# A change to a kernel

A Trainium2 kernel in Tile for eight cores. Each change is traced through the code before it is run; then its result is given, and at the end why.

## The inputs

From the reference program:

~~~python
kernel_name = 'mk_conv_attn_hybrid_d2_conv_nchw512_r2_f0da52'
~~~

The reference program's inputs, by name, type and shape, before any split over the cores:

~~~text
x: bfloat16 [16, 256, 32, 32]
L0_conv_norm_w: bfloat16 [256]
L0_conv_norm_b: bfloat16 [256]
L0_conv_qkv_w: bfloat16 [768, 256]
L0_conv_qkv_b: bfloat16 [768]
L0_conv_proj_w: bfloat16 [256, 256]
L0_conv_proj_b: bfloat16 [256]
L1_ffn_weight: bfloat16 [256, 256]
L1_ffn_bias: bfloat16 [256]
~~~

## The kernel

This version passes the check below.

~~~python
import concourse.bass as bass
import concourse.tile as tile
from concourse import mybir
from concourse.libnrt import PhysicalAddress, get_dma_mask_from_physical, logical_to_physical_core_id
from concourse.masks import make_identity
F32 = mybir.dt.float32
BF16 = mybir.dt.bfloat16
AF = mybir.ActivationFunctionType
OP = mybir.AluOpType
AX = mybir.AxisListType
ET = mybir.EngineType
N_IMG = 2
T = 1024
NT = 8
CH = 256
CT = CH // 128
NCH = T // CH
VW = 260
HB = 4
def input_shard_spec():
    return {"x": (("core_a", "core_b", "hbm"), None, None, None)}
def kernel(tc, ins, outs):
    nc = tc.nc
    x = ins["x"]
    out = outs[0].rearrange("(r b) (h p) y z -> b h p r (y z)", p=128, b=N_IMG)
    groups = [list(range(8))]
    with (
        tc.sbuf_pool(name="const", bufs=1) as cp,
        tc.sbuf_pool(name="img", bufs=2) as ip,
        tc.sbuf_pool(name="work", bufs=2) as wp,
        tc.sbuf_pool(name="small", bufs=6) as sp,
        tc.psum_pool(name="ps_s", bufs=2) as ps_s,
        tc.psum_pool(name="ps_a", bufs=2) as ps_a,
        tc.psum_pool(name="ps_m", bufs=2) as ps_m,
    ):
        nc.scalar.preload_act_table_set("natural_log_exp_and_others")
        X = [ip.tile([128, 2, T], BF16, name="X") for _ in range(N_IMG)]
        def load_x(b, h, eng):
            eng.dma_start(out=X[b][:, h, :], in_=x[b].rearrange("(h p) y z -> h p (y z)", p=128)[h])
        load_x(0, 0, nc.sync)
        load_x(0, 1, nc.scalar)
        wqkv = cp.tile([128, 6, 256], BF16, name="wqkv")
        nc.sync.dma_start(out=wqkv[:], in_=ins["L0_conv_qkv_w"].rearrange("(k p) c -> p k c", p=128))
        vrow = cp.tile([12, 128], BF16, name="vrow")
        nc.sync.dma_start(out=vrow[0:2, :], in_=ins["L0_conv_norm_w"].rearrange("(k p) -> k p", p=128))
        nc.sync.dma_start(out=vrow[2:4, :], in_=ins["L0_conv_norm_b"].rearrange("(k p) -> k p", p=128))
        nc.sync.dma_start(out=vrow[4:10, :], in_=ins["L0_conv_qkv_b"].rearrange("(k p) -> k p", p=128))
        nc.sync.dma_start(out=vrow[10:12, :], in_=ins["L1_ffn_bias"].rearrange("(k p) -> k p", p=128))
        wproj = cp.tile([128, 2, 256], BF16, name="wproj")
        nc.sync.dma_start(out=wproj[:], in_=ins["L0_conv_proj_w"].rearrange("(k p) c -> p k c", p=128))
        bp_row = cp.tile([1, 256], BF16, name="bp_row")
        nc.sync.dma_start(out=bp_row[:], in_=ins["L0_conv_proj_b"].rearrange("(o c) -> o c", o=1))
        load_x(1, 0, nc.sync)
        load_x(1, 1, nc.sync)
        wffn = cp.tile([128, 2, 256], BF16, name="wffn")
        nc.sync.dma_start(out=wffn[:], in_=ins["L1_ffn_weight"].rearrange("(k p) c -> p k c", p=128))
        ident = cp.tile([128, 128], BF16, name="ident")
        make_identity(nc, ident[:])
        gmat = cp.tile([128, 128], F32, name="gmat")
        nc.gpsimd.memset(gmat[:], 0.0)
        for g in range(4):
            nc.gpsimd.memset(gmat[32 * g:32 * g + 32, 32 * g:32 * g + 32], 1.0 / 32768)
        onesm = cp.tile([128, 128], F32, name="onesm")
        nc.gpsimd.memset(onesm[:], 1.0 / 65536)
        ones_bf = cp.tile([128, 128], BF16, name="ones_bf")
        nc.gpsimd.memset(ones_bf[:], 1.0)
        neg1 = cp.tile([128, 1], F32, name="neg1")
        nc.gpsimd.memset(neg1[:], -1.0)
        V, XT, TN = [], [], []
        for b in range(N_IMG):
            V.append([cp.tile([128, VW], BF16, name=f"V{b}{j}") for j in range(NT)])
            TN.append([cp.tile([128, VW], BF16, name=f"TN{b}{j}") for j in range(NT)])
            XT.append([cp.tile([128, 256], BF16, name=f"XT{b}{j}") for j in range(NT)])
            for j in range(NT):
                nc.gpsimd.memset(V[b][j][:, 256:257], 1.0)
                nc.gpsimd.memset(TN[b][j][:, 256:257], 1.0)
        OB = [[cp.tile([128, 2, CH], BF16, name=f"ob{b}{c}") for c in range(NCH)] for b in range(N_IMG)]
        stage = cp.tile([128, N_IMG, NCH, 7, 2 * CH], BF16, name="stage")
        def load_vecs():
            pv = ps_m.tile([128, 12], BF16, name="m")
            nc.tensor.transpose(pv[:], vrow[:], ident[0:12, 0:12])
            vf = cp.tile([128, 12], F32, name="vf")
            nc.vector.tensor_copy(out=vf[:], in_=pv[:])
            vecs = cp.tile([128, 12], BF16, name="vecs")
            nc.vector.tensor_copy(out=vecs[:], in_=pv[:])
            return vf, vecs
        def weights_attn():
            A = cp.tile([128, 2, 256], BF16, name="A")
            wpT = cp.tile([128, 2, 256], BF16, name="wpT")
            wvp = cp.tile([128, 2, 256], BF16, name="wvp")
            kb = cp.tile([128, 2], F32, name="kb")
            bvb = cp.tile([128, 2, 128], BF16, name="bvb")
            pm = ps_m.tile([128, 2, 256], F32, name="m")
            for hc in range(2):
                for k in range(2):
                    nc.tensor.matmul(pm[:, hc, :], lhsT=wqkv[:, k, hc * 128:hc * 128 + 128],
                                     rhs=wqkv[:, 2 + k, :], start=k == 0, stop=k == 1)
            nc.vector.tensor_copy(out=A[:], in_=pm[:])
            pt = ps_m.tile([128, 2, 256], BF16, name="m")
            for a in range(2):
                for k in range(2):
                    nc.tensor.transpose(pt[:, k, a * 128:a * 128 + 128],
                                        wproj[:, a, k * 128:k * 128 + 128], ident[:])
            nc.scalar.activation(wpT[:], pt[:], AF.Copy)
            pm = ps_m.tile([128, 2, 256], F32, name="m")
            for hc in range(2):
                for k in range(2):
                    nc.tensor.matmul(pm[:, hc, :], lhsT=wqkv[:, 4 + k, hc * 128:hc * 128 + 128],
                                     rhs=wpT[:, k, :], start=k == 0, stop=k == 1)
            nc.scalar.activation(wvp[:], pm[:], AF.Copy)
            pk = ps_m.tile([128, 2], F32, name="m")
            for hc in range(2):
                for k in range(2):
                    nc.tensor.matmul(pk[:, hc:hc + 1], lhsT=wqkv[:, 2 + k, hc * 128:hc * 128 + 128],
                                     rhs=vecs[:, 4 + k:5 + k], start=k == 0, stop=k == 1)
            nc.vector.tensor_copy(out=kb[:], in_=pk[:])
            for k in range(2):
                nc.vector.tensor_scalar(bvb[:, k, :], ones_bf[:], vf[:, 8 + k:9 + k], None, OP.mult)
            return A, wpT, wvp, kb, bvb
        def weights_ffn():
            tot = cp.tile([128, 2], F32, name="tot")
            nc.vector.tensor_reduce(out=tot[:, 0:1], in_=wffn[:], axis=AX.XY, op=OP.add)
            nc.vector.tensor_reduce(out=tot[:, 1:2], in_=wffn[:], axis=AX.XY, op=OP.add,
                                    apply_absolute_value=True)
            pm = ps_m.tile([128, 2], F32, name="m")
            nc.tensor.matmul(pm[:], lhsT=onesm[:], rhs=tot[:], start=True, stop=True)
            mg = cp.tile([128, 2], F32, name="mg")
            nc.vector.tensor_copy(out=mg[:], in_=pm[:])
            gt = wp.tile([128, 2, 256], BF16, name="z")
            lt = wp.tile([128, 2, 256], BF16, name="z")
            sg = cp.tile([128, 2, 256], BF16, name="sg")
            nc.vector.tensor_scalar(gt[:], wffn[:], mg[:, 0:1], 0.0, OP.subtract, OP.is_gt)
            nc.vector.tensor_scalar(lt[:], wffn[:], mg[:, 0:1], 0.0, OP.subtract, OP.is_lt)
            nc.vector.tensor_tensor(sg[:], gt[:], lt[:], OP.subtract)
            g7 = cp.tile([128, 1], F32, name="g7")
            nc.vector.tensor_scalar(g7[:], mg[:, 1:2], 7.0, None, OP.mult)
            qb = cp.tile([128, 2], F32, name="qb")
            nc.vector.tensor_scalar(qb[:], vf[:, 10:12], 7.0, 192.0, OP.mult, OP.add)
            return sg, g7, qb
        def gn_sums(b, split):
            me = sp.tile([128, 2, 2], F32, name="gme")
            if split:
                junk = wp.tile([128, T], BF16, name="sq")
                nc.scalar.activation(junk[:], X[b][:, 1, :], AF.Copy, accum_out=me[:, 0, 1:2])
                nc.scalar.activation(junk[:], X[b][:, 1, :], AF.Square, accum_out=me[:, 1, 1:2])
            nh = 1 if split else 2
            for h in range(nh):
                st = sp.tile([128, 2, 6], F32, name="gst")
                for n in range(2):
                    nc.vector.bn_stats(out=st[:, n, :], in_=X[b][:, h, n * 512:n * 512 + 512])
                mv = sp.tile([128, 2], F32, name="gmv")
                nc.vector.bn_aggr(out=mv[:], in_=st[:])
                nc.vector.tensor_scalar(me[:, 0, h:h + 1], mv[:, 0:1], 1024.0, None, OP.mult)
                sq = sp.tile([128, 1], F32, name="gsq")
                nc.vector.scalar_tensor_tensor(sq[:], mv[:, 0:1], mv[:, 0:1], mv[:, 1:2], OP.mult, OP.add)
                nc.vector.tensor_scalar(me[:, 1, h:h + 1], sq[:], 1024.0, None, OP.mult)
            return me
        def gn_coef(me):
            nw, nb = vf[:, 0:2], vf[:, 2:4]
            pg = ps_m.tile([128, 4], F32, name="m")
            nc.tensor.matmul(pg[:], lhsT=gmat[:], rhs=me[:].rearrange("p a h -> p (a h)"), start=True, stop=True)
            gm = sp.tile([128, 4], F32, name="ggm")
            nc.vector.tensor_copy(out=gm[:], in_=pg[:])
            va = sp.tile([128, 2], F32, name="gva")
            nc.vector.tensor_tensor(va[:], gm[:, 0:2], gm[:, 0:2], OP.mult)
            nc.vector.tensor_tensor(va[:], gm[:, 2:4], va[:], OP.subtract)
            nc.vector.tensor_scalar(va[:], va[:], 0.0, 1e-5, OP.max, OP.add)
            rs = sp.tile([128, 2], F32, name="grs")
            nc.scalar.activation(rs[:], va[:], AF.Ln)
            nc.scalar.activation(rs[:], rs[:], AF.Exp, scale=-0.5)
            s = ip.tile([128, 2], F32, name="gs")
            nc.vector.tensor_tensor(s[:], rs[:], nw, OP.mult)
            t = ip.tile([128, 2], F32, name="gt_")
            nc.vector.tensor_tensor(t[:], gm[:, 0:2], s[:], OP.mult)
            nc.vector.tensor_tensor(t[:], nb, t[:], OP.subtract)
            return s, t
        def transpose_x(b, eng):
            for j in range(0, NT, 2):
                pt = ps_a.tile([128, 2, 2, 128], BF16, name="a")
                for q in range(2):
                    for h in range(2):
                        nc.tensor.transpose(pt[:, q, h, :], X[b][:, h, (j + q) * 128:(j + q) * 128 + 128], ident[:])
                for q in range(2):
                    o = XT[b][j + q][:]
                    i = pt[:, q].rearrange("p h t -> p (h t)")
                    if eng is nc.scalar:
                        nc.scalar.activation(o, i, AF.Copy)
                    else:
                        nc.vector.tensor_copy(out=o, in_=i)
        class Image:
            pass
        def attn1_init(im, W, s, t):
            A, wpT, wvp, kb, bvb = W
            b = im.b
            im.As = ip.tile([128, 2, 256], BF16, name="As")
            im.Wv = ip.tile([128, 2, 256], BF16, name="Wv")
            tb = ip.tile([128, 2], BF16, name="gtb")
            im.gb = ip.tile([128, 2], F32, name="gb")
            im.s = s
            for h in range(2):
                nc.vector.tensor_scalar(im.As[:, h, :], A[:, h, :], s[:, h:h + 1], None, OP.mult)
            nc.vector.tensor_copy(out=tb[:], in_=t[:])
            pk = ps_m.tile([128, 2], F32, name="m")
            for hc in range(2):
                for k in range(2):
                    nc.tensor.matmul(pk[:, hc:hc + 1], lhsT=A[:, k, hc * 128:hc * 128 + 128],
                                     rhs=tb[:, k:k + 1], start=k == 0, stop=k == 1)
            nc.vector.tensor_tensor(im.gb[:], pk[:], kb[:], OP.add)
            nc.vector.tensor_tensor(im.gb[:], im.gb[:], s[:], OP.mult)
            im.Gs = ip.tile([128, 2, T], BF16, name="Gs")
            im.rec = ip.tile([128, NT], F32, name="rec1")
            im.t1 = ip.tile([128, NT, 256], F32, name="t1")
            im.mv = ip.tile([128, NT, 2], F32, name="mv1")
            im.uT = ip.tile([128, 2, T], BF16, name="uT")
            im.E1, im.E2, im.lt = [], [], {}
        def attn1_g(im):
            for hc in range(2):
                pg = ps_s.tile([128, T], F32, name="s")
                for k in range(2):
                    for n in range(2):
                        nc.tensor.matmul(pg[:, n * 512:n * 512 + 512], lhsT=im.As[:, k, hc * 128:hc * 128 + 128],
                                         rhs=X[im.b][:, k, n * 512:n * 512 + 512], start=k == 0, stop=k == 1)
                o, sc, bi = im.Gs[:, hc, :], im.s[:, hc:hc + 1], im.gb[:, hc:hc + 1]
                if hc == 0:
                    nc.scalar.activation(o, pg[:], AF.Identity, bias=bi, scale=sc)
                else:
                    nc.vector.tensor_scalar(o, pg[:], sc, bi, OP.mult, OP.add)
        def attn1_const(im, W, t):
            A, wpT, wvp, kb, bvb = W
            for h in range(2):
                nc.vector.tensor_scalar(im.Wv[:, h, :], wvp[:, h, :], im.s[:, h:h + 1], None, OP.mult)
            tbb = ip.tile([128, 2, 128], BF16, name="tbb")
            for k in range(2):
                nc.vector.tensor_scalar(tbb[:, k, :], ones_bf[:], t[:, k:k + 1], None, OP.mult)
            pc = ps_m.tile([128, 256], F32, name="m")
            for k in range(2):
                nc.tensor.matmul(pc[:], lhsT=tbb[:, k, :], rhs=wvp[:, k, :], start=k == 0, stop=False)
            for k in range(2):
                nc.tensor.matmul(pc[:], lhsT=bvb[:, k, :], rhs=wpT[:, k, :], start=False, stop=False)
            nc.tensor.matmul(pc[:], lhsT=ones_bf[0:1, :], rhs=bp_row[:], start=False, stop=True)
            im.crow = ip.tile([128, 256], F32, name="crow")
            nc.vector.tensor_copy(out=im.crow[:], in_=pc[:])
        def attn1_s(im, j):
            b = im.b
            ps = ps_s.tile([128, T], F32, name="s")
            for k in range(2):
                for n in range(2):
                    nc.tensor.matmul(ps[:, n * 512:n * 512 + 512], lhsT=X[b][:, k, j * 128:j * 128 + 128],
                                     rhs=im.Gs[:, k, n * 512:n * 512 + 512], start=k == 0, stop=k == 1)
            e = ip.tile([128, T], BF16, name=f"E{j}")
            nc.scalar.activation(e[:], ps[:], AF.Exp, scale=1.0 / 16)
            im.E1.append(e)
        def attn1_v(im, j):
            b = im.b
            pv = ps_a.tile([128, 512], F32, name="a")
            for k in range(2):
                nc.tensor.matmul(pv[:, 0:256], lhsT=X[b][:, k, j * 128:j * 128 + 128], rhs=im.Wv[:, k, :],
                                 start=k == 0, stop=k == 1)
            nc.vector.tensor_tensor(V[b][j][:, 0:256], pv[:, 0:256], im.crow[:], OP.add)
        def attn1_av(im, i):
            b = im.b
            pa = ps_a.tile([128, 512], F32, name="a")
            for j in range(NT):
                nc.tensor.matmul(pa[:, 0:257], lhsT=im.E1[j][:, i * 128:i * 128 + 128], rhs=V[b][j][:, 0:257],
                                 start=j == 0, stop=j == NT - 1)
            nc.vector.reciprocal(im.rec[:, i:i + 1], pa[:, 256:257])
            nc.vector.scalar_tensor_tensor(im.t1[:, i, :], pa[:, 0:256], im.rec[:, i:i + 1], XT[b][i][:], OP.mult, OP.add)
            bs = sp.tile([128, 6], F32, name="bs")
            nc.vector.bn_stats(out=bs[:], in_=im.t1[:, i, :])
            nc.vector.bn_aggr(out=im.mv[:, i, :], in_=bs[:])
            if i % HB == HB - 1:
                ln1_vec(im, i - HB + 1)
        def ln1_vec(im, i0):
            b, mv = im.b, im.mv
            va = mv[:, i0:i0 + HB, 1]
            pw = sp.tile([128, 2 * HB], F32, name="pw")
            rr = sp.tile([128, HB], F32, name="rr")
            nc.vector.tensor_scalar(pw[:, 0:HB], va, 1e-5, None, OP.add)
            nc.vector.reciprocal(rr[:], pw[:, 0:HB])
            nc.vector.scalar_tensor_tensor(rr[:], va, 256.0, rr[:], OP.mult, OP.mult)
            nc.vector.tensor_scalar(pw[:, HB:], rr[:], 1e-30, None, OP.max)
            ro = sp.tile([128, 2 * HB], F32, name="ro")
            nc.scalar.activation(pw[:], pw[:], AF.Ln)
            nc.scalar.activation(ro[:, 0:HB], pw[:, 0:HB], AF.Exp, scale=-0.5)
            nc.scalar.activation(ro[:, HB:], pw[:, HB:], AF.Exp, scale=0.5)
            gg = sp.tile([128, HB], F32, name="gg")
            nc.vector.tensor_scalar(gg[:], ro[:, HB:], 1e-12, None, OP.add)
            nc.vector.reciprocal(gg[:], gg[:])
            im.dg = []
            for q in range(HB):
                i = i0 + q
                nc.vector.tensor_scalar(TN[b][i][:, 0:256], im.t1[:, i, :], mv[:, i, 0:1], ro[:, q:q + 1],
                                        OP.subtract, OP.mult)
                d = wp.tile([128, 128], BF16, name=f"dg{q}")
                nc.vector.tensor_scalar(d[:], ident[:], gg[:, q:q + 1], None, OP.mult)
                im.dg.append(d)
        def ln1_u(im, i0):
            for hc in range(2):
                pu = ps_m.tile([128, HB * 128], F32, name="m")
                for q in range(HB):
                    nc.tensor.matmul(pu[:, q * 128:q * 128 + 128], lhsT=TN[im.b][i0 + q][:, hc * 128:hc * 128 + 128],
                                     rhs=im.dg[q][:], start=True, stop=True)
                nc.scalar.activation(im.uT[:, hc, i0 * 128:i0 * 128 + HB * 128], pu[:], AF.Copy)
        def attn2_s(im, i):
            uT = im.uT
            c0 = i * 128
            ps = ps_s.tile([128, T], F32, name="s")
            pieces = [(lo, hi) for lo, hi in ((c0, 512), (max(c0, 512), T)) if lo < hi]
            for k in range(2):
                for lo, hi in pieces:
                    nc.tensor.matmul(ps[:, lo:hi], lhsT=uT[:, k, c0:c0 + 128], rhs=uT[:, k, lo:hi],
                                     start=k == 0, stop=k == 1)
            sq = wp.tile([128, T], BF16, name="sq")
            nc.scalar.activation(sq[:, c0:], ps[:, c0:], AF.Square)
            e = ip.tile([128, T], BF16, name=f"E{i}")
            nc.scalar.activation(e[:, c0:], sq[:, c0:], AF.Exp, bias=neg1[:])
            im.E2.append(e)
        def attn2_t(im, i):
            if i == NT - 1:
                return
            w = T - i * 128 - 128
            pt = ps_m.tile([128, T], BF16, name="m")
            for q in range(i + 1, NT):
                nc.tensor.transpose(pt[:, (q - i - 1) * 128:(q - i) * 128], im.E2[i][:, q * 128:q * 128 + 128], ident[:])
            lt = wp.tile([128, (NT - 1) * 128], BF16, name="LT")
            nc.vector.tensor_copy(out=lt[:, 0:w], in_=pt[:, 0:w])
            im.lt[i] = lt
        def attn2_av(im, i):
            b, c0 = im.b, i * 128
            pa = ps_a.tile([128, 512], F32, name="a")
            for j in range(NT):
                lhs = im.E2[j][:, c0:c0 + 128] if j <= i else im.lt[i][:, (j - i - 1) * 128:(j - i) * 128]
                nc.tensor.matmul(pa[:, 0:257], lhsT=lhs, rhs=TN[b][j][:, 0:257], start=j == 0, stop=j == NT - 1)
            c, q = divmod(i, CT)
            if q == 0:
                im.t3[c] = wp.tile([128, CT, 256], BF16, name="t3")
                im.mv2[c] = sp.tile([128, CT, 2], F32, name="mv2")
            t3, mv = im.t3[c], im.mv2[c]
            rec = sp.tile([128, 1], F32, name="rec2")
            nc.vector.reciprocal(rec[:], pa[:, 256:257])
            nc.vector.scalar_tensor_tensor(t3[:, q, :], pa[:, 0:256], rec[:], im.t1[:, i, :], OP.mult, OP.add)
            bs = sp.tile([128, 6], F32, name="bs")
            nc.vector.bn_stats(out=bs[:], in_=t3[:, q, :])
            nc.vector.bn_aggr(out=mv[:, q, :], in_=bs[:])
            if q == CT - 1:
                r2 = sp.tile([128, CT], F32, name="r2")
                nc.vector.tensor_scalar(r2[:], mv[:, :, 1], 1e-5, None, OP.add)
                nc.scalar.activation(r2[:], r2[:], AF.Ln)
                nc.scalar.activation(r2[:], r2[:], AF.Exp, scale=-0.5)
                z = wp.tile([128, CT, 256], BF16, name="z")
                for q in range(CT):
                    nc.vector.tensor_scalar(z[:, q, :], t3[:, q, :], mv[:, q, 0:1], r2[:, q:q + 1], OP.subtract, OP.mult)
                im.z[c] = z
        def ffn_t(im, c):
            pz = ps_m.tile([128, 2, 2, CH], BF16, name="m")
            for h in range(2):
                for q in range(CT):
                    nc.tensor.transpose(pz[:, 1, h, q * 128:q * 128 + 128], im.t3[c][:, q, h * 128:h * 128 + 128], ident[:])
            for h in range(2):
                for q in range(CT):
                    nc.tensor.transpose(pz[:, 0, h, q * 128:q * 128 + 128], im.z[c][:, q, h * 128:h * 128 + 128], ident[:])
            zT = wp.tile([128, 2, CH], BF16, name="zT")
            tT = wp.tile([128, 2, CH], F32, name="tT")
            nc.scalar.activation(zT[:], pz[:, 0], AF.Copy)
            nc.scalar.activation(tT[:], pz[:, 1], AF.Copy, bias=-192.0 / 7)
            im.zT[c], im.tT[c] = zT, tT
        def ffn_mm(im, c):
            sg, g7, qb = W2
            py = ps_a.tile([128, 2, CH], F32, name="a")
            for o in range(2):
                for k in range(2):
                    nc.tensor.matmul(py[:, o, :], lhsT=sg[:, k, o * 128:o * 128 + 128], rhs=im.zT[c][:, k, :],
                                     start=k == 0, stop=k == 1)
            qt = wp.tile([128, 2, CH], BF16, name="qt")
            for o in range(2):
                nc.scalar.activation(qt[:, o, :], py[:, o, :], AF.Identity, bias=qb[:, o:o + 1], scale=g7[:])
            nc.vector.tensor_scalar(qt[:], qt[:], 185.0, 199.0, OP.max, OP.min)
            nc.vector.scalar_tensor_tensor(OB[im.b][c][:], qt[:], 1.0 / 7, im.tT[c][:], OP.mult, OP.add)
        def gather(cc):
            for arm in tc.SwitchCoreId([ET.Pool, ET.SP], n=128):
                me = arm.logical % 8
                base = arm.logical - me
                dst = PhysicalAddress.from_phys(logical_to_physical_core_id(base, arm.node_id_4), node_id=arm.node_id_4)
                if me == 0:
                    cc.wait_entry_barrier(synchronizes=[stage[:]])
                for b in range(N_IMG):
                    for c in range(NCH):
                        sem = cc.sems[b * NCH + c]
                        ob = OB[b][c]
                        if me == 0:
                            inc = 0
                            for r in range(1, 8):
                                m = get_dma_mask_from_physical(logical_to_physical_core_id(base + r, arm.node_id_4), dst.phys)
                                inc += bin(m).count("1")
                            cc.wait_inc(sem, inc, acquire=[stage[:, b, c]])
                            st = stage[:, b, c].rearrange("p r (h t) -> h p r t", h=2)
                            for h in range(2):
                                nc.sync.dma_start(out=out[b, h, :, 1:8, c * CH:c * CH + CH], in_=st[h])
                        else:
                            cc.remote_dma(stage[:, b, c, me - 1, :], ob[:].rearrange("p h t -> p (h t)"),
                                          remote_sem=sem, pid=dst.pnc, routing_id=dst.rid,
                                          dma_engine_mask=get_dma_mask_from_physical(arm.pa.phys, dst.phys))
                        if me == 0:
                            nc.sync.dma_start(out=out[b, :, :, 0, c * CH:c * CH + CH].rearrange("h p t -> p h t"), in_=ob[:])
        with tc.collective(replica_groups=groups, shared_outs=[stage[:]], sems=N_IMG * NCH) as cc:
            ia, ib = Image(), Image()
            for b, im in enumerate((ia, ib)):
                im.b = b
                im.t3, im.mv2, im.z, im.zT, im.tT = {}, {}, {}, {}, {}
            with tc.manual_schedule(engines={ET.PE}):
                me0 = gn_sums(0, True)
                vf, vecs = load_vecs()
                W1 = weights_attn()
                transpose_x(0, nc.scalar)
                c0 = gn_coef(me0)
                attn1_init(ia, W1, *c0)
                attn1_g(ia)
                attn1_s(ia, 0)
                attn1_const(ia, W1, c0[1])
                for j in range(1, NT):
                    attn1_s(ia, j)
                    attn1_v(ia, j - 1)
                    if j == 2:
                        me1 = gn_sums(1, False)
                    if j == 4:
                        transpose_x(1, nc.vector)
                    if j == 6:
                        c1 = gn_coef(me1)
                        W2 = weights_ffn()
                    if j == 7:
                        attn1_init(ib, W1, *c1)
                attn1_v(ia, 7)
                attn1_g(ib)
                attn1_const(ib, W1, c1[1])
                for j in range(NT):
                    attn1_av(ia, j)
                    attn1_s(ib, j)
                    attn1_v(ib, j)
                    if j == 5:
                        ln1_u(ia, 0)
                steps2 = {}
                def step2(im, i):
                    if i + 2 < NT:
                        attn2_s(im, i + 2)
                    if 0 <= i + 1 < NT:
                        attn2_t(im, i + 1)
                    if i >= 3 and i % 2 == 1:
                        ffn_t(im, (i - 3) // 2)
                    if 0 <= i < NT:
                        attn2_av(im, i)
                    if i >= 4 and i % 2 == 0:
                        ffn_mm(im, (i - 4) // 2)
                attn1_av(ib, 0)
                attn1_av(ib, 1)
                ln1_u(ia, 4)
                attn1_av(ib, 2)
                step2(ia, -2)
                attn1_av(ib, 3)
                step2(ia, -1)
                attn1_av(ib, 4)
                step2(ia, 0)
                attn1_av(ib, 5)
                ln1_u(ib, 0)
                step2(ia, 1)
                attn1_av(ib, 6)
                step2(ia, 2)
                attn1_av(ib, 7)
                step2(ia, 3)
                step2(ia, 4)
                ln1_u(ib, 4)
                step2(ib, -2)
                step2(ia, 5)
                step2(ib, -1)
                step2(ia, 6)
                step2(ib, 0)
                step2(ia, 7)
                step2(ib, 1)
                step2(ia, 8)
                step2(ib, 2)
                step2(ia, 9)
                step2(ib, 3)
                step2(ia, 10)
                for i in range(4, 11):
                    step2(ib, i)
            gather(cc)
~~~

## The check

Each version is built for the chip and then run in the instruction-level simulator with its race detector on. The run must end, and the outputs must be finite and agree with the reference within bounds. A version can fail by a data race, a semaphore race, a deadlock, NaN or inf, wrong values, a read of memory that it has not written, or a refusal by the build. The simulator fills memory that was never written with NaN and refuses most reads of bytes that still belong to an earlier tile. Tile gives a tile its slot at its first write; tiles of one tag take their slots in the order in which the code first writes them, while other ready work may be reordered; a deadlock over slots is found when the kernel is built.

## Change 1, to the kernel above

~~~diff
--- before.py
+++ after.py
@@ -17,6 +17,7 @@
 NCH = T // CH
 VW = 260
 HB = 4
+REC_MIN, REC_MAX = 1e-15, 1e10
 def input_shard_spec():
     return {"x": (("core_a", "core_b", "hbm"), None, None, None)}
 def kernel(tc, ins, outs):
@@ -64,6 +65,8 @@
         nc.gpsimd.memset(onesm[:], 1.0 / 65536)
         ones_bf = cp.tile([128, 128], BF16, name="ones_bf")
         nc.gpsimd.memset(ones_bf[:], 1.0)
+        ones_f = cp.tile([128, 1], F32, name="ones_f")
+        nc.gpsimd.memset(ones_f[:], 1.0)
         neg1 = cp.tile([128, 1], F32, name="neg1")
         nc.gpsimd.memset(neg1[:], -1.0)
         V, XT, TN = [], [], []
@@ -257,12 +260,12 @@
                 nc.tensor.matmul(pv[:, 0:256], lhsT=X[b][:, k, j * 128:j * 128 + 128], rhs=im.Wv[:, k, :],
                                  start=k == 0, stop=k == 1)
             nc.vector.tensor_tensor(V[b][j][:, 0:256], pv[:, 0:256], im.crow[:], OP.add)
-        def attn1_av(im, i):
+        def attn1_av(im, i, lhs=None):
             b = im.b
             pa = ps_a.tile([128, 512], F32, name="a")
             for j in range(NT):
-                nc.tensor.matmul(pa[:, 0:257], lhsT=im.E1[j][:, i * 128:i * 128 + 128], rhs=V[b][j][:, 0:257],
-                                 start=j == 0, stop=j == NT - 1)
+                l = im.E1[j][:, i * 128:i * 128 + 128] if lhs is None else lhs[:, j * 128:j * 128 + 128]
+                nc.tensor.matmul(pa[:, 0:257], lhsT=l, rhs=V[b][j][:, 0:257], start=j == 0, stop=j == NT - 1)
             nc.vector.reciprocal(im.rec[:, i:i + 1], pa[:, 256:257])
             nc.vector.scalar_tensor_tensor(im.t1[:, i, :], pa[:, 0:256], im.rec[:, i:i + 1], XT[b][i][:], OP.mult, OP.add)
             bs = sp.tile([128, 6], F32, name="bs")
@@ -270,6 +273,42 @@
             nc.vector.bn_aggr(out=im.mv[:, i, :], in_=bs[:])
             if i % HB == HB - 1:
                 ln1_vec(im, i - HB + 1)
+        def attn1_check(im):
+            lo = sp.tile([128, NT], F32, name="lo")
+            nc.vector.tensor_scalar(lo[:], im.rec[:], REC_MIN, None, OP.is_ge)
+            ok = sp.tile([128, NT], F32, name="ok")
+            nc.vector.scalar_tensor_tensor(ok[:], im.rec[:], REC_MAX, lo[:], OP.is_le, OP.mult)
+            okm = sp.tile([128, 1], F32, name="okm")
+            nc.vector.tensor_reduce(out=okm[:], in_=ok[:], axis=AX.X, op=OP.min)
+            pf = ps_m.tile([1, 1], F32, name="m")
+            nc.tensor.matmul(pf[:], lhsT=okm[:], rhs=ones_f[:], start=True, stop=True)
+            im.flag = cp.tile([1, 1], mybir.dt.int32, name=f"flag{im.b}")
+            nc.vector.tensor_copy(out=im.flag[:], in_=pf[:])
+        def attn1_guard(im):
+            n_ok = nc.values_load(im.flag[0:1, 0:1], engines=[ET.PE, ET.Activation, ET.DVE], min_val=0, max_val=128)
+            with tc.If(n_ok < 128):
+                attn1_exact(im)
+        def attn1_exact(im):
+            b = im.b
+            for i in range(NT):
+                ps = ps_s.tile([128, T], F32, name="s")
+                for k in range(2):
+                    for n in range(2):
+                        nc.tensor.matmul(ps[:, n * 512:n * 512 + 512], lhsT=im.Gs[:, k, i * 128:i * 128 + 128],
+                                         rhs=X[b][:, k, n * 512:n * 512 + 512], start=k == 0, stop=k == 1)
+                mx = sp.tile([128, 1], F32, name="mx")
+                nc.vector.tensor_reduce(out=mx[:], in_=ps[:], axis=AX.X, op=OP.max)
+                nc.vector.tensor_scalar(mx[:], mx[:], -1.0 / 16, None, OP.mult)
+                e = wp.tile([128, T], BF16, name="sq")
+                nc.scalar.activation(e[:], ps[:], AF.Exp, bias=mx[:], scale=1.0 / 16)
+                pt = ps_m.tile([128, T], BF16, name="m")
+                for j in range(NT):
+                    nc.tensor.transpose(pt[:, j * 128:j * 128 + 128], e[:, j * 128:j * 128 + 128], ident[:])
+                et = wp.tile([128, T], BF16, name="ET", bufs=1)
+                nc.vector.tensor_copy(out=et[:], in_=pt[:])
+                attn1_av(im, i, et)
+                if i % HB == HB - 1:
+                    ln1_u(im, i - HB + 1)
         def ln1_vec(im, i0):
             b, mv = im.b, im.mv
             va = mv[:, i0:i0 + HB, 1]
@@ -407,27 +446,38 @@
             for b, im in enumerate((ia, ib)):
                 im.b = b
                 im.t3, im.mv2, im.z, im.zT, im.tT = {}, {}, {}, {}, {}
-            with tc.manual_schedule(engines={ET.PE}):
+            def step2(im, i):
+                if i + 2 < NT:
+                    attn2_s(im, i + 2)
+                if 0 <= i + 1 < NT:
+                    attn2_t(im, i + 1)
+                if i >= 3 and i % 2 == 1:
+                    ffn_t(im, (i - 3) // 2)
+                if 0 <= i < NT:
+                    attn2_av(im, i)
+                if i >= 4 and i % 2 == 0:
+                    ffn_mm(im, (i - 4) // 2)
+            with tc.manual_schedule(engines={ET.PE, ET.DVE, ET.Activation}):
                 me0 = gn_sums(0, True)
                 vf, vecs = load_vecs()
                 W1 = weights_attn()
-                transpose_x(0, nc.scalar)
                 c0 = gn_coef(me0)
                 attn1_init(ia, W1, *c0)
                 attn1_g(ia)
                 attn1_s(ia, 0)
                 attn1_const(ia, W1, c0[1])
+            with tc.manual_schedule(engines={ET.PE}):
                 for j in range(1, NT):
                     attn1_s(ia, j)
                     attn1_v(ia, j - 1)
+                    if j == 1:
+                        transpose_x(0, nc.vector)
                     if j == 2:
                         me1 = gn_sums(1, False)
                     if j == 4:
-                        transpose_x(1, nc.vector)
+                        c1 = gn_coef(me1)
                     if j == 6:
-                        c1 = gn_coef(me1)
                         W2 = weights_ffn()
-                    if j == 7:
                         attn1_init(ib, W1, *c1)
                 attn1_v(ia, 7)
                 attn1_g(ib)
@@ -438,22 +488,13 @@
                     attn1_v(ib, j)
                     if j == 5:
                         ln1_u(ia, 0)
-                steps2 = {}
-                def step2(im, i):
-                    if i + 2 < NT:
-                        attn2_s(im, i + 2)
-                    if 0 <= i + 1 < NT:
-                        attn2_t(im, i + 1)
-                    if i >= 3 and i % 2 == 1:
-                        ffn_t(im, (i - 3) // 2)
-                    if 0 <= i < NT:
-                        attn2_av(im, i)
-                    if i >= 4 and i % 2 == 0:
-                        ffn_mm(im, (i - 4) // 2)
+                transpose_x(1, nc.scalar)
                 attn1_av(ib, 0)
                 attn1_av(ib, 1)
                 ln1_u(ia, 4)
+                attn1_check(ia)
                 attn1_av(ib, 2)
+                attn1_guard(ia)
                 step2(ia, -2)
                 attn1_av(ib, 3)
                 step2(ia, -1)
@@ -468,18 +509,19 @@
                 step2(ia, 3)
                 step2(ia, 4)
                 ln1_u(ib, 4)
+                attn1_check(ib)
+                step2(ia, 5)
+                attn1_guard(ib)
                 step2(ib, -2)
-                step2(ia, 5)
+                step2(ia, 6)
                 step2(ib, -1)
-                step2(ia, 6)
+                step2(ia, 7)
                 step2(ib, 0)
-                step2(ia, 7)
+                step2(ia, 8)
                 step2(ib, 1)
-                step2(ia, 8)
+                step2(ia, 9)
                 step2(ib, 2)
-                step2(ia, 9)
-                step2(ib, 3)
                 step2(ia, 10)
-                for i in range(4, 11):
+                for i in range(3, 11):
                     step2(ib, i)
             gather(cc)
~~~

### Trace

1. Hunks in order, no judgement.
- Constants `REC_MIN, REC_MAX`; new const tile `ones_f` [128,1] F32, memset on GpSimd.
- `attn1_av` takes an optional `lhs`.
- `attn1_check`: tags `lo`, `ok`, `okm` (pool `sp`), one `m` PSUM tile `pf` [1,1], const tiles `flag0` and `flag1`.
- `attn1_guard`: `values_load` and `tc.If`. `attn1_exact`: tags `s`, `mx`, `sq`, `m`, `ET` (bufs=1), and through its callees `a`, `bs`, `pw`, `rr`, `ro`, `gg`, `dg0..3`.
- `step2` moves up. The first section is now manual on PE, DVE and ACT; a second section is manual on PE.
- `transpose_x(0)` moves to j == 1 on DVE, `transpose_x(1)` to after the loop on ACT, `gn_coef(me1)` to j == 4, `attn1_init(ib)` to j == 6.
- Checks and guards are inserted; the `step2` interleave shifts by one.

2. Does SBUF hold the additions? Bytes per partition, each tile rounded up to 32.
- `const`: wqkv 3072, vrow 256, wproj 1024, bp_row 512, wffn 1024, ident 256, gmat 512, onesm 512, ones_bf 256, ones_f 32, neg1 32: 7488. V and TN are 32 tiles of 544: 17408. XT 8192, OB 8192, stage 2·4·7·512·2 = 57344. Weights, vectors and flags: 64+32+3·1024+32+512+32+32+1024+32+32+64 = 4928. Pool: 103552.
- `img`: X 4096, gs and gt_ 64, As and Wv 2048, gtb and gb 64, Gs 4096, rec1 32, t1 8192, mv1 64, uT 4096, tbb 512, crow 1024, E0..E7 16384: 40672, doubled 81344.
- `work`: z 1024, sq 2048, dg 1024, LT 1792, t3 1024, zT 1024, tT 2048, qt 1024: 11008, doubled 22016. ET with one buffer adds 2048.
- `small`: 18 tags of 32 and gst of 64: 640, times 6 = 3840.
- Total: 212800. The Trainium skill gives 224 KiB less 16 KiB of DMA scratch, about 208 KiB = 212992. It fits with few bytes left. A second ET buffer would not have fitted. Any further reservation by the builder is not printed, so a small risk remains.

3. PSUM: `s` is 4 KiB, two banks, times 2; `a` 2 banks; `m` 2 banks: eight in all. `pf` and the exact path's `pt` (1024 BF16 = 2048 bytes) each fit one `m` bank. No growth.

4. Could the three-engine manual section stall on slots? The `m` tiles come in the order pv, pm, pt, pm, pk, pg, pk, pc. Each is copied out by DVE or ACT in code before the tile two later is written. `s` takes hc=0, hc=1, then `attn1_s(ia, 0)`; the first `s` is drained by the ACT Identity, which precedes the Exp in code. `me0` is written by ACT and then DVE before `gn_coef`. No instruction needs one that lies later in code, so code order on all three engines can run.

5. The moved transposes. `transpose_x(0, nc.vector)` follows `attn1_v(ia, 0)`; its four `a` tiles rotate through two slots, each drained by two DVE copies. All XT[0] writes precede `attn1_av(ia, 0)`. `transpose_x(1, nc.scalar)` writes XT[1] just before `attn1_av(ib, 0)` reads `XT[b][i]`. X has two slots for two images, so neither is displaced. Both closed.

6. The earlier `gn_coef` and init. `me1` comes at j=2, c1 at j=4, `attn1_init(ib)` at j=6 after `weights_ffn`. The init uses A, kb and c1, all made. Gs, t1, uT, mv1 and rec1 take their second slots. `W2` is set before any `ffn_mm`. Closed.

7. The check. `attn1_av(ia, 0..7)` writes all eight columns of `rec` before `attn1_check(ia)`; for `ib`, `attn1_av(ib, 7)` precedes its check. `ok` is 1 where 1e-15 <= rec <= 1e10, else 0; the min over the row gives `okm`. `nc.tensor.matmul(pf[:], lhsT=okm[:], rhs=ones_f[:]` has shapes [128,1] and [128,1], out [1,1], fp32 as with `gmat`. Its result is exactly the number of good partitions, at most 128, an exact float and an exact int32. `pf` is drained by DVE, which may read PSUM, into SBUF. `ones_f` is filled by its memset. Operands legal.

8. Is the branch taken wrongly? Taking it needs a denominator above 1e15 or below 1e-10. With 1024 terms exp(s/16), that needs scaled scores near +28 or all near -30. The reference's data are not printed, but a normalised input is unlikely to reach that. The taken branch is checked below as well.

9. The taken branch. Normal path: `ps[j, i]` = X block j against Gs column i, so Gs is the query side. Exact path: `lhsT=im.Gs[:, k, i*128...]`, `rhs=X[b]`, giving rows of queries over keys. The row maximum is scaled by -1/16 and used as the Exp bias: exp((s-max)/16). The transposes give key rows by query columns, and `lhs[:, j * 128:...]` matches E1's layout. For i=3, `ln1_vec(im, 0)` refreshes `im.dg` and TN0..3, then `ln1_u(im, 0)` reads them; i=7 does the same for the rest. Both paths give the same softmax up to rounding.

10. When the branch is skipped, is anything unwritten? t1, rec, mv, TN and uT were already written by the normal path. `im.dg` is replaced in Python during tracing by tiles written only inside the If; is it read outside afterwards? For `ia`, `ln1_u(ia, 4)` came before the guard. For `ib`, `ln1_u(ib, 4)` also precedes its guard. `im.t1` is never rebound. No read of a conditional tile escapes the block.

11. Slots across the If, which is scheduled as one unit. At guard(ia), after `attn1_av(ib, 2)`, dg has had ia0 and ia4, both consumed; ib's first dg comes at `attn1_av(ib, 3)`, later in code. At guard(ib), live work tiles are lt[6], z[2], t3[2], zT[1] and tT[1]; the block uses none of those tags. Its `sq`, `dg`, `a`, `m` and `s` predecessors are all read earlier in code. ET with one slot: the write for i=1 waits for the eight matmuls of i=0, earlier on PE. `lhs` being given avoids E1, so the E slots release as before. No cycle.

12. Accesses on the two sides of the If: uT, TN and t1 are written inside and read after by `attn2_s(ia, 0)` and `attn2_av`. These are ordinary tile accesses that Tile tracks, and the If cannot interleave with outside work. The flag is loaded on PE, ACT and DVE, exactly the engines with instructions in the body. How semaphores are balanced on a skipped branch is the builder's work and not printed.

13. The shifted interleave. LT: ib lt[0] at `step2(ib, -1)` follows `step2(ia, 6)`, where lt[6] was read; lt[5] went at step 5. t3: ib t3[0] at `step2(ib, 0)` follows ia7, whose `ffn_t(2)` freed t3[2]; ib t3[1] at ib2 follows ia9, which freed t3[3]. z: ib z[0] at ib1 sits beside ia z[3]; z[1] at ib3 comes after `ffn_t(0)`. zT and tT: ia's last pair ends at ia10, before ib3. `range(3, 11)` covers the removed `step2(ib, 3)`. All within two slots.

14. Weighing. No certain fault was found. The riskiest access is the conditional rewrite of TN and uT, closed by `ln1_u` preceding each guard and by Tile tracking the later reads. The remaining doubts are the narrow SBUF margin, which would be a build refusal, and the handling of the If inside a manual schedule. The forecast is a pass.

Verdict before the run: it passes the check (chance of passing: 69 in 100).

### Result

The version passed the check.

## Why change 1 passed

A near version deadlocked:

~~~text
concourse.bass_interp.DeadlockException: Deadlock detected!
Tile LT_1746 (needed by I-1726, BassTileConditionalBlock from kernel.py::289) is waiting for a slot of tag 'LT' (without tag= or offset=, a tile's tag is its name) of pool 'work' (bufs=2); only 1 of that tag's slots is held (by LT_1677), but this control-flow block can't start until as many are free as its body uses.
If the tiles on a line above must be live at the same time, raise bufs= for their tag or give some of them another tag.
Core 0, ins I-2082, InstMatmult from kernel.py::350 deadlocked waiting for instruction I-1897, InstActivation from kernel.py::342 to complete in instruction I-2082
[cut]
~~~

From that version to this one:

~~~diff
--- before.py
+++ after.py
@@ -305,5 +305,5 @@
                 for j in range(NT):
                     nc.tensor.transpose(pt[:, j * 128:j * 128 + 128], e[:, j * 128:j * 128 + 128], ident[:])
-                et = wp.tile([128, T], BF16, name="LT")
+                et = wp.tile([128, T], BF16, name="ET", bufs=1)
                 nc.vector.tensor_copy(out=et[:], in_=pt[:])
                 attn1_av(im, i, et)
@@ -362,5 +362,5 @@
             for q in range(i + 1, NT):
                 nc.tensor.transpose(pt[:, (q - i - 1) * 128:(q - i) * 128], im.E2[i][:, q * 128:q * 128 + 128], ident[:])
-            lt = wp.tile([128, T], BF16, name="LT")
+            lt = wp.tile([128, (NT - 1) * 128], BF16, name="LT")
             nc.vector.tensor_copy(out=lt[:, 0:w], in_=pt[:, 0:w])
             im.lt[i] = lt
~~~

The easiest place to break is `attn1_guard(ib)`. It stands between `step2(ia, 5)`, where `attn2_t(ia, 6)` writes `lt[6]`, and `step2(ia, 6)`, where `attn2_av` reads it. One `LT` slot is therefore held across the `If`.

The rule comes from the message: the block "can't start until as many are free as its body uses". In the near version the body's `et` had the name `LT`, with two slots. Its eight trips use both, one was held by `LT_1677`, and the reader that would free it comes after the block in manual PE order. The block is likely `ib`'s and the holder `lt[6]`; at `attn1_guard(ia)` no `step2` has yet run.

Here `name="ET", bufs=1` gives the body a tag that nothing outside uses. The other scratch tiles held across that guard (`z[2]`, `t3[2]`, `zT[1]`, `tT[1]`, E2) have tags from which the body takes no slot; `t1`, `rec`, `mv`, `TN` and `uT` are also held, and the body rewrites them in the slots they already have. The body's `s`, `m`, `a`, `sq`, `dg` and small tags have been read by earlier code.

`LT` cut to `(NT - 1) * 128` columns makes room: by the trace's sum the total is 212800 bytes against about 208 KiB. Two 2048-byte `LT` slots beside `ET` would make 213312. The cut is safe because `w` is at most 896.

On a chip. No chip run of this version is shown, and a pass in the simulator leaves that open.

The trace in hindsight. Step 11 decided it: it listed the tiles live at `attn1_guard(ib)`, `lt[6]` among them, and found that the block uses none of their tags. It treated the `If` as one unit but did not state the message's rule that the block needs its slots free before it starts, and it left out the small tags, which are also drained earlier.

The sums in step 2 recount to 212800. Step 12 left semaphore balancing to the builder, and step 8 guessed at unprinted input data.

The pass settles the narrow SBUF margin and the build of an `If` inside the manual schedule. Whether the branch was taken is not shown; its exact path counts as not run.

To carry over. When a conditional block is added to a Tile kernel, list every tile written before it and read after it, and check that each tag from which the body takes slots has as many free at entry as the body takes; tiles that the body rewrites in the slots they already have need none. Give body scratch its own tag where one is held, and re-add the SBUF bytes.
